# A change to a kernel

A Trainium2 kernel in raw Bass. Each change is traced through the code before it is run; then its result is given, and at the end why.

## The inputs

From the reference program:

~~~python
kernel_name = 'mk_xattn_seq_d2_seqx_r4_ddf4c1'
~~~

The reference program's inputs, by name, type and shape:

~~~text
x: float32 [4, 512, 256]
ctx_768: float32 [4, 1601, 192]
L0_xattn_Wq1: float32 [256, 1024]
L0_xattn_Wk1: float32 [256, 1024]
L0_xattn_Wv1: float32 [256, 1024]
L0_xattn_Wo1: float32 [1024, 256]
L0_xattn_bo1: float32 [256]
L0_xattn_Wq2: float32 [256, 1024]
L0_xattn_Wk2: float32 [192, 1024]
L0_xattn_Wv2: float32 [192, 1024]
L0_xattn_Wo2: float32 [1024, 256]
L0_xattn_bo2: float32 [256]
L0_xattn_Wp: float32 [256, 2048]
L0_xattn_bp: float32 [2048]
L0_xattn_Wf: float32 [1024, 256]
L0_xattn_bf: float32 [256]
L0_xattn_g1: float32 [256]
L0_xattn_b1: float32 [256]
L0_xattn_g2: float32 [256]
L0_xattn_b2: float32 [256]
L0_xattn_g3: float32 [256]
L0_xattn_b3: float32 [256]
L1_xattn_sq_w: float32 [256, 256]
L1_xattn_sk_w: float32 [256, 256]
L1_xattn_sv_w: float32 [256, 256]
L1_xattn_so_w: float32 [256, 256]
L1_xattn_so_b: float32 [256]
L1_xattn_cq_w: float32 [256, 256]
L1_xattn_ck_w: float32 [192, 256]
L1_xattn_cv_w: float32 [192, 256]
L1_xattn_co_w: float32 [256, 256]
L1_xattn_co_b: float32 [256]
L1_xattn_n1_g: float32 [256]
L1_xattn_n1_b: float32 [256]
L1_xattn_n2_g: float32 [256]
L1_xattn_n2_b: float32 [256]
L1_xattn_n3_g: float32 [256]
L1_xattn_n3_b: float32 [256]
L1_xattn_n4_g: float32 [256]
L1_xattn_n4_b: float32 [256]
L1_xattn_f1_w1: float32 [256, 1024]
L1_xattn_f1_b1: float32 [1024]
L1_xattn_f1_w2: float32 [1024, 256]
L1_xattn_f1_b2: float32 [256]
L1_xattn_f2_w1: float32 [256, 1024]
L1_xattn_f2_b1: float32 [1024]
L1_xattn_f2_w2: float32 [1024, 256]
L1_xattn_f2_b2: float32 [256]
~~~

## The kernel

This version passes the check below. Parts that the changes do not touch are left out, as marked.

~~~python
from contextlib import ExitStack
import concourse.bass as bass
from concourse import mybir
F32 = mybir.dt.float32
F32R = mybir.dt.float32r
ALU = mybir.AluOpType
ACT = mybir.ActivationFunctionType
AX = mybir.AxisListType
P = 128
B = 4
NQ = 512
DIM = 256
KT = DIM // P
# ... lines 14 to 16 left out
SC = 1601
SCP = SC + 1
HEADS = 16
FF = 1024
FT = FF // P
EPS = 1e-5
BANK = 512
class Attention:
    def __init__(self, name, layer, keys, cross):
        self.name, self.layer, self.keys, self.cross = name, layer, keys, cross
# ... lines 27 to 31 left out
        self.NG = B * self.groups_b
        self.kp = keys + keys % 2
        self.NC = -(-keys // P)
        self.NCP = -(-self.NC // 2)
        self.U = self.NCP * self.G
        self.scale = self.dh ** -0.5
        self.NB = -(-keys // BANK)
        self.blk = keys if self.NB == 1 else 402
        self.block_at = [0] if self.NB == 1 else [0, 400, 800, keys - 402]
        self.rows = self.inner // self.groups_b
    def chunk_rows(self, c):
        return min(P, self.keys - c * P)
    def pair(self, cp):
        return [c for c in (2 * cp, 2 * cp + 1) if c < self.NC]
SELF0 = Attention("self0", 0, NQ, False)
CROSS0 = Attention("cross0", 0, SC, True)
SELF1 = Attention("self1", 1, NQ, False)
CROSS1 = Attention("cross1", 1, SC, True)
VECTORS = [("L0_xattn_bo1", 2), ("L0_xattn_bo2", 2), ("L0_xattn_bp", 16), ("L0_xattn_bf", 2),
           ("L0_xattn_g1", 2), ("L0_xattn_b1", 2), ("L0_xattn_g2", 2), ("L0_xattn_b2", 2),
           ("L0_xattn_g3", 2), ("L0_xattn_b3", 2), ("L1_xattn_so_b", 2), ("L1_xattn_co_b", 2),
           ("L1_xattn_n1_g", 2), ("L1_xattn_n1_b", 2), ("L1_xattn_n2_g", 2), ("L1_xattn_n2_b", 2),
           ("L1_xattn_n3_g", 2), ("L1_xattn_n3_b", 2), ("L1_xattn_n4_g", 2), ("L1_xattn_n4_b", 2),
           ("L1_xattn_f1_b1", 8), ("L1_xattn_f1_b2", 2), ("L1_xattn_f2_b1", 8), ("L1_xattn_f2_b2", 2)]
VEC_AT, _n = {}, 0
for _name, _w in VECTORS:
    VEC_AT[_name] = _n
    _n += _w
NVEC = _n
def words(ap):
    return ap.bitcast(F32) if ap.dtype == F32R else ap
class Program:
    def __init__(self, nc, ins, out, keep):
        self.nc, self.ins, self.out, self.keep = nc, ins, out, keep
        self.phase_sems, self.old_sems, self.handles, self.old_handles = ExitStack(), ExitStack(), [], []
        def dram(name, shape, dt):
            return nc.dram_tensor(name, shape, dt, kind="Internal").ap()
        self.x = dram("x_scratch", [B, P, KT, NQ], F32)
        self.q, self.k, self.v, self.o = {}, {}, {}, {}
        for a in (SELF0, CROSS0, SELF1, CROSS1):
            self.q[a.name] = [dram(f"q_{p}_{a.name}", [a.NG, a.rows, NQ], F32) for p in ("hi", "lo")]
# ... lines 73 to 78 stand in the diff
        self.ident = self.sbuf("ident", [P, P], F32)
        self.den_pick = self.sbuf("den_pick", [P, 4], F32)
    def sbuf(self, name, shape, dt):
        return self.keep.enter_context(self.nc.sbuf_tensor(name, shape, dt))
    def sem(self, name):
        handle = self.phase_sems.enter_context(self.nc.semaphore(name))
        self.handles.append(handle)
        return handle
    def start_phase(self):
        self.old_sems.close()
        self.old_sems, self.old_handles = self.phase_sems, self.handles
        self.phase_sems, self.handles = ExitStack(), []
    def clear_old(self, pool):
        for handle in self.old_handles:
            pool.sem_clear(handle)
    def vcol(self, name, t):
        at = VEC_AT[name] + t
        return self.vec[:, at:at + 1]
def setup_phase(pr):
    nc = pr.nc
    pr.start_phase()
    vec_loaded, const_step = pr.sem("vec_loaded"), pr.sem("const_step")
    with ExitStack() as st:
        block = st.enter_context(nc.Block())
        @block.sync
        def _(sp):
            sp.dma_start(pr.vec[:], pr.ins["vec"]).then_inc(vec_loaded, 16)
            sp.wait_ge(vec_loaded, 16)
        @block.gpsimd
        def _(pool):
            nc.gpsimd.memset(pr.ones[:], 1.0)
            nc.gpsimd.memset(pr.mean_ones[:], 1.0 / DIM)
            nc.gpsimd.memset(pr.ident[:], 0.0).then_inc(const_step, 1)
            nc.gpsimd.memset(pr.den_pick[:], 0.0).then_inc(const_step, 1)
            pool.wait_ge(const_step, 2)
            nc.gpsimd.affine_select(out=pr.ident[:], in_=pr.ident[:], compare_op=ALU.not_equal, fill=1.0,
                                    base=0, pattern=[[-1, P]], channel_multiplier=1).then_inc(const_step, 1)
            nc.gpsimd.affine_select(out=pr.den_pick[:], in_=pr.den_pick[:], compare_op=ALU.not_equal, fill=1.0,
                                    base=-16, pattern=[[-32, 4]], channel_multiplier=1).then_inc(const_step, 1)
            pool.wait_ge(const_step, 4)
def project_phase(pr, name, after=None, ff=None, attn=None, x_in=None, x_out=None):
# ... lines 120 to 124 left out
    cross = a is not None and a.cross
    qt = a.inner // P if attn else 0
    kcols = ([(0, NQ)] if not cross else [(0, 402), (402, 400), (802, 400), (1202, 400)]) if attn else []
    vhalf = a.inner // min(a.inner, BANK) if attn else 0
    vw = a.inner // vhalf if attn else 0
    NV = a.NC if attn else 0
    AHEAD = {("mean", 0), ("var", 0), ("scale", 0), ("shift", 0), ("after", 0), ("after", 1), ("residual", 0)}
    prologue = [("after", 0), ("after", 1), ("residual", 0)] * bool(after)
    prologue += [("mean", 0), ("var", 0), ("scale", 0), ("shift", 0)]
    qs = [("q", m) for m in range(qt)]
    ks = [("k", m) for m in range(qt * len(kcols))]
    vs = [("v", ch) for ch in range(NV)]
    kvs = sorted(ks + vs, key=lambda step: (step[1] + 0.5) / len(ks if step[0] == "k" else vs))
    gates = [("gate", m) for m in range(FT)] + [("gate_end", 0)]
    outs = [("out", m) for m in range(KT)]
    if ff and attn and cross:
        order = (gates[:1] + [("context", 0)] + gates[1:] + outs + [("after", 0), ("mean", 1), ("swap_x", 0)]
                 + ks[:2] + [("var", 1), ("after", 1)] + ks[2:4] + [("scale", 1)] + ks[4:6] + [("shift", 1)]
                 + ks[6:] + [("residual", 0)] + qs + [("mean", 0)] + vs[:3] + [("var", 0)] + vs[3:6]
                 + [("scale", 0)] + vs[6:8] + [("shift", 0)] + vs[8:])
    elif ff and attn:
        order = (gates + outs + [("after", 0), ("mean", 1), ("swap_x", 0), ("var", 1), ("after", 1),
                                 ("scale", 1), ("shift", 1), ("residual", 0)] + qs[:1] + [("mean", 0)] + qs[1:]
                 + ks[:1] + [("var", 0)] + ks[1:] + vs[:2] + [("scale", 0), ("shift", 0)] + vs[2:])
    elif attn and cross:
        order = ([("swap_x", 0)] + qs[:4] + [("context", 0)] + qs[4:] + [("after", 0), ("after", 1),
                 ("residual", 0)] + kvs[:2] + [("mean", 0)] + kvs[2:5] + [("var", 0)] + kvs[5:8] + [("scale", 0)]
                 + kvs[8:10] + [("shift", 0)] + kvs[10:])
    elif attn:
        order = ([("swap_x", 0)] + qs[:4] + [("mean", 0)] + qs[4:6] + [("var", 0)] + qs[6:] + kvs[:5]
                 + [("scale", 0)] + kvs[5:] + [("shift", 0)])
    else:
        order = gates + [("after", 0)] + outs + [("swap_x", 0), ("after", 1), ("residual", 0), ("mean", 0),
                                                 ("var", 0), ("scale", 0), ("shift", 0)]
# ... lines 159 to 166 left out
    NAB = 2 if after else 4
    NSPLIT = qt * (1 + len(kcols))
    SPL = 4
    VPL = 4 if cross and ff else 2
# ... lines 171 to 177 left out
    def sem(what):
        return pr.sem(f"{name}_{what}")
    w_raw = [sem(f"w_raw{s}") for s in range(5 + bool(ff) + geglu)]
    w_hi, w_split = sem("w_hi"), sem("w_split")
    x_loaded, o_loaded, x_stored = sem("x_loaded"), sem("o_loaded"), sem("x_stored")
    ctx_loaded, ctx_hi_done, ctx_split = sem("ctx_loaded"), sem("ctx_hi_done"), sem("ctx_split")
    d_tile, d_read, a_tile, a_read = sem("d_tile"), sem("d_read"), sem("a_tile"), sem("a_read")
    r_tile, r_read = sem("r_tile"), sem("r_read")
    HALVES = [slice(0, NQ // 2), slice(NQ // 2, NQ)]
    centred = sem("centred")
    squared, inverted, rooted, scaled = sem("squared"), sem("inverted"), sem("rooted"), sem("scaled")
    z_hi_done, z_done = sem("z_hi_done"), sem("z_done")
    u_hi, u_lo, hi_done = sem("u_hi"), sem("u_lo"), sem("hi_done")
    split_stored = [sem(f"split_stored{s}") for s in range(SPL)]
    pad_done = sem("pad_done")
    v_stored = [sem(f"v_stored{s}") for s in range(VPL)]
    with ExitStack() as st:
        def sb(what, shape, dt=F32):
            return st.enter_context(nc.sbuf_tensor(f"{name}_{what}", shape, dt))
# ... lines 197 to 230 left out
        ps = st.enter_context(nc.psum_tensor(f"{name}_ps", [P, 8, BANK], F32))
        pieces, split_by = [], {}
        for which, hi, lo, p, t, n in weights:
            src = pr.ins[which].rearrange("(t p) n -> p t n", p=p)
            for_context = cross and which in attn[4:6]
            step = 1 if for_context else max(1, 1024 // n)
# ... lines 237 to 254 left out
        block = st.enter_context(nc.Block())
        def product3(out, w, wsl, y, ysl, kts):
            n = 0
            for kt in range(kts):
                for wi, yi in ((0, 0), (0, 1), (1, 0)):
                    last = nc.tensor.matmul(out, w[wi][(slice(None), kt) + wsl], y[yi][(slice(None), kt) + ysl],
# ... lines 261 to 263 left out
        def product5(out, x_, xsl, y, ysl):
# ... lines 265 to 268 left out
            for n, (p_, r_) in enumerate(pairs):
                last = nc.tensor.matmul(out, p_[:, xsl], r_[:, ysl], start=(n == 0), stop=(n == 4))
# ... lines 271 to 277 left out
        def _(sp):
            def load_x(b):
                sp.dma_start(x_from[:], x_in[bass.ds(b, 1)].rearrange("b p t n -> (b p) t n")).then_inc(x_loaded, 16)
# ... lines 281 to 290 left out
            def store_split(b, step, d, scr, m, c0, w):
                n = split_no[step]
                sp.wait_ge(d_read, 1 + d_count(b, d) + 1)
# ... lines 294 to 296 left out
            def element(b, steps, more):
                d = ac = 0
                if after and more:
                    sp.wait_ge(r_read, KT * (b + 1))
                    load_x(b + 1)
                for kind, m in steps:
                    if kind == "swap_x":
                        if x_out is not None:
                            sp.wait_ge(d_read, 1 + d_count(b, d))
                            sp.dma_start(x_out[bass.ds(b, 1)].rearrange("b p t n -> (b p) t n"), x[:])\
                                .then_inc(x_stored, 16)
                        elif more:
                            sp.wait_ge(d_read, 1 + d_count(b, d))
                            load_x(b + 1)
                    elif (kind, m) == ("after", 1) and more > 1:
                        sp.wait_ge(r_tile, KT * (b + 2))
                        load_o(b + 2)
                    elif kind == "context":
                        if more:
                            sp.wait_ge(ctx_split, b + 1)
# ... lines 317 to 321 left out
                    elif kind == "v":
                        sp.wait_ge(a_read, 1 + b * NA + ac + vhalf)
                        r = a.chunk_rows(m)
                        dst = pr.v[a.name][bass.ds(b * a.groups_b, a.groups_b), 0:r, m, :]
# ... lines 326 to 357 left out
        def _(pool):
            pr.clear_old(pool)
            if attn and a.layer == 1:
                pad = v_sb[:].rearrange("p s (h m) -> p (s h) m", m=32)
                nc.gpsimd.memset(pad[:, :, 16:32], 0.0).then_inc(pad_done, 1)
                pool.wait_ge(pad_done, 1)
                nc.gpsimd.memset(pad[:, :, 16:17], 1.0).then_inc(pad_done, 1)
        @block.tensor
        def _(pe):
            def element(b, steps):
# ... lines 368 to 376 left out
                def statistic(src):
                    out = d_bank()
                    for kt in range(KT):
                        last = nc.tensor.matmul(out, pr.mean_ones[:], src[:, kt, :],
                                                start=(kt == 0), stop=(kt == KT - 1))
                    last.then_inc(d_tile, 1)
                for kind, m in steps:
# ... lines 384 to 403 left out
                    elif kind == "gate":
# ... lines 405 to 407 left out
                        g0 = FF * geglu + m * P
# ... lines 409 to 417 left out
                    elif kind in ("q", "k", "v"):
                        pe.wait_ge(w_split, len(pieces))
                        if kind == "q" or not cross:
                            pe.wait_ge(z_done, ln_no(last_ln(), b) + 1)
                            src = z[-1]
# ... lines 423 to 427 left out
                        elif kind == "k":
                            t, c0, w = k_place(m)
                            rows, cols, out = slice(t * P, (t + 1) * P), slice(c0, c0 + w), d_bank()[:, 0:w]
                            if cross:
                                last = product5(out, wk, rows, c, cols)
                            else:
                                last = product3(out, wk, (rows,), src, (cols,), KT)
                            last.then_inc(d_tile, 1)
                        else:
                            r = a.chunk_rows(m)
                            for hf in range(vhalf):
                                rows, cols = slice(m * P, m * P + r), slice(hf * vw, (hf + 1) * vw)
                                out = a_bank()[0:r, 0:vw]
                                if cross:
                                    last = product5(out, c, rows, wv, cols)
# ... lines 443 to 627 left out
def attend_phase(pr, name, a):
    nc = pr.nc
    pr.start_phase()
    G, M, NC, NCP, U, NG, KP, NB, S = a.G, a.M, a.NC, a.NCP, a.U, a.NG, a.kp, a.NB, a.keys
    wide = a.layer == 0
    SLOTS = 3 if a.cross else 4
    RC = SLOTS
    IH = 4 * NB
    NI = IH * G
# ... lines 637 to 639 left out
    E = NC * G
    MXB, SCB = (3, 3) if a.cross else (4, 2)
# ... lines 642 to 654 left out
    if wide and NCP > 2:
        RECIP_AT = [DEN_AT + 2 + k for k in range(4)]
        DIVIDE_AT = RECIP_AT[3] + 1
    elif wide:
        RECIP_AT, DIVIDE_AT = [DEN_AT + 2, DEN_AT + 4, DEN_AT + 4, DEN_AT + 5], DEN_AT + 5
    else:
        DIVIDE_AT = DEN_AT + 2
    HIGH_AT = DIVIDE_AT + 1
# ... lines 663 to 670 left out
    def sem(what):
        return pr.sem(f"{name}_{what}")
    loaded = [sem(f"loaded{r}") for r in range(SLOTS)]
    loaded2 = [sem(f"loaded_second{r}") for r in range(SLOTS)]
    zeros_set, first_zeros, ones_set = sem("zeros_set"), sem("first_zeros"), sem("ones_set")
    item_done, item_read, max_done = sem("item_done"), sem("item_read"), sem("max_done")
    row_done, row_copied = sem("row_done"), sem("row_copied")
    st_done, exp_done, pv_done, pv_copied = sem("st_done"), sem("exp_done"), sem("pv_done"), sem("pv_copied")
    pool_sum, dve_sum, merged = sem("pool_sum"), sem("dve_sum"), sem("merged")
    den_done, den_copied, inverted, divided = sem("den_done"), sem("den_copied"), sem("inverted"), sem("divided")
    spread = sem("spread")
    aux_read = den_copied if wide else divided
    o_hi_done, o_lo_done = sem("o_hi_done"), sem("o_lo_done")
    o_stored = [sem(f"o_stored{s}") for s in range(SLOTS)]
    with ExitStack() as st:
        def sb(what, shape, dt=F32):
            return st.enter_context(nc.sbuf_tensor(f"{name}_{what}", shape, dt))
        MR = 64 if wide else 96
        ROWS = 65 if wide else P
        kst = [sb(f"k_stack{r}", [P, G, KP], F32R) for r in range(SLOTS)]
        qst = [sb(f"q_stack{r}", [P, G, NQ], F32R) for r in range(SLOTS)]
# ... lines 692 to 694 left out
        prob = sb("prob", [P, RC, G, 2, BANK])
        blk_max = sb("blk_max", [P, SLOTS, G, 4, NB])
        row_max = sb("row_max", [P, SLOTS, G, 4, 1]) if NB > 1 else blk_max
# ... lines 698 to 700 left out
        if wide:
            den = sb("den", [P, SLOTS, NQ])
        else:
            inv_cols = sb("inv_cols", [P, SLOTS, 4 * G])
        o_full = sb("o_full", [P, SLOTS, NQ])
        o_hi, o_lo = sb("o_hi", [P, SLOTS, NQ], F32R), sb("o_lo", [P, SLOTS, NQ], F32R)
        mx = st.enter_context(nc.psum_tensor(f"{name}_mx", [P, MXB, BANK], F32))
        sc = st.enter_context(nc.psum_tensor(f"{name}_sc", [P, SCB, BANK], F32))
        pv = st.enter_context(nc.psum_tensor(f"{name}_pv", [P, BANK], F32))
        aux = st.enter_context(nc.psum_tensor(f"{name}_aux", [P, BANK], F32))
        block = st.enter_context(nc.Block())
# ... lines 712 to 732 left out
        def _(sp):
            def load(q, c):
                r, one = c % SLOTS, bass.ds(SLOTS * q + c, 1)
                k_hi, k_lo = (t[one].rearrange("g (h r) s -> r (g h) s", h=G) for t in pr.k[a.name])
                q_hi, q_lo = (t[one].rearrange("g (h r) s -> r (g h) s", h=G) for t in pr.q[a.name])
                if wide:
                    moves = [(kst[r][0:64], k_hi), (kst[r][64:128], k_lo), (qst[r][0:64], q_hi),
                             (qst[r][64:128], q_hi), (k2[r][0:64], k_hi), (q2[r][0:64], q_lo)]
                else:
                    moves = [(kst[r][16 * n:16 * n + 16], (k_hi, k_lo)[n % 2]) for n in range(4)]
                    moves += [(qst[r][16 * n:16 * n + 16], (q_hi, q_lo)[n // 2]) for n in range(4)]
                vs = pr.v[a.name][one].rearrange("g p c m -> (g p) c m")
                full = S // P
                moves.append((v[r][:, 0:full, :], vs[:, 0:full, :]))
                if full < NC:
                    rows = a.chunk_rows(full)
                    moves.append((v[r][0:rows, full:NC, :], vs[0:rows, full:NC, :]))
                assert len(moves) == NLOAD + NLOAD2
                for m, (dst, src) in enumerate(moves):
                    sp.dma_start(words(dst), src).then_inc(loaded[r] if m < NLOAD else loaded2[r], 16)
            def store(q, c):
                r, i = c % SLOTS, SLOTS * q + c
                sp.wait_ge(o_lo_done, i + 1)
                for dst, src in zip(pr.o[a.name], (o_hi, o_lo)):
                    sp.dma_start(dst[bass.ds(i, 1)].rearrange("i p n -> (i p) n"), words(src[:, r, :]))\
                        .then_inc(o_stored[r], 16)
            def main(q, c, n):
                if n != 0:
                    sp.wait_ge(pv_done, (SLOTS * q + c) * NC)
                if n is None or n + SLOTS - 1 < NG:
                    load(q, c + SLOTS - 1)
                if exists(n, LOW_AT // U):
                    store(q, c - LOW_AT // U)
            for stored in o_stored:
                sp.sem_inc(stored, 1)
            for g in range(SLOTS - 1):
                load(0, g)
            groups(sp, main, SLOTS - 1)
            for g in range(NG - LOW_AT // U, NG):
                store(g // SLOTS, g % SLOTS)
            for r in range(SLOTS):
                sp.wait_ge(o_stored[r], 1 + 32 * len(range(r, NG, SLOTS)))
        @block.gpsimd
        def _(pool):
            pr.clear_old(pool)
            for r in range(SLOTS):
                if not wide and r == 0:
                    pool.wait_ge(first_zeros, 2)
                elif not wide:
                    nc.gpsimd.memset(kst[r][64:P].bitcast(F32), 0.0).then_inc(zeros_set, 1)
                    nc.gpsimd.memset(qst[r][64:P].bitcast(F32), 0.0).then_inc(zeros_set, 1)
                    pool.wait_ge(zeros_set, 2 * r)
                nc.gpsimd.memset(k2[r][MR:MR + 1].bitcast(F32), 1.0).then_inc(ones_set, 1)
                pool.wait_ge(ones_set, r + 1)
            def main(q, c, n):
                i = SLOTS * q + c
                for m, (cp, h) in enumerate(pool_sums):
                    pool.wait_ge(exp_done, i * E + chunk_step(cp, h + 1, 0))
                    if cp == 1:
                        if n != 0:
                            pool.wait_ge(merged, (i - 1) * G + h + 1)
                        other = prob_of(c, 0, h)
                    else:
                        pool.wait_ge(pool_sum, i * len(pool_sums) + m - G + 1)
                        other = prob_sum[:, h]
                    nc.gpsimd.tensor_tensor(prob_sum[:, h], prob_of(c, cp, h), other, ALU.add)\
                        .then_inc(pool_sum, 1)
                    if NCP == 2:
                        pool.wait_ge(pool_sum, i * len(pool_sums) + m + 1)
                        if n != 0:
                            pool.wait_ge(den_done, i)
                        nc.gpsimd.tensor_tensor(chunk_sum[:, h, :], prob_sum[:, h, 0, :], prob_sum[:, h, 1, :],
                                                ALU.add).then_inc(merged, 1)
            if wide:
                groups(pool, main, 1)
        @block.tensor
        def _(pe):
            def item(q, c, n, m):
# ... lines 811 to 813 left out
                rows = P if wide else 96
                h, t, at = m // IH, m % IH // NB, a.block_at[m % NB]
                if not (n == 0 and m < MXB):
                    pe.wait_ge(item_read, i * NI + m - MXB + 1)
                nc.tensor.matmul(mx[:, (c * NI + m) % MXB, 0:a.blk], qst[r][0:rows, h, t * P:(t + 1) * P],
                                 kst[r][0:rows, h, at:at + a.blk], start=True, stop=True)\
                    .then_inc(item_done, 1)
            def row(q, c, h, n, dens):
                r, i = c % SLOTS, SLOTS * q + c
                if NB > 1:
                    pe.wait_ge(max_done, i * G + h + 1)
                else:
                    pe.wait_ge(item_read, i * NI + (h + 1) * IH)
# ... lines 827 to 830 left out
                for t in range(4):
                    last = nc.tensor.transpose(aux[0:1, t * P:(t + 1) * P], row_max[:, r, h, t], pr.ident[:])
                last.then_inc(row_done, 1)
            def scores(q, c, u, k, n):
                r, cp, h = c % SLOTS, u // G, u % G
                ch, e = 2 * cp + k, chunk_step(cp, h, k)
                rows, k0 = a.chunk_rows(ch), ch * P
                if not (n == 0 and e < SCB):
                    pe.wait_ge(exp_done, (SLOTS * q + c) * E + e - SCB + 1)
                out = sc[0:rows, (c * E + e) % SCB, :]
                if wide:
                    nc.tensor.matmul(out, kst[r][:, h, k0:k0 + rows], qst[r][:, h, :], start=True, stop=False)
                nc.tensor.matmul(out, k2[r][0:ROWS, h, k0:k0 + rows], q2[r][0:ROWS, h, :],
                                 start=not wide, stop=True).then_inc(st_done, 1)
            def values(q, c, j):
                r, i, cp = c % SLOTS, SLOTS * q + c, j // 2
                pe.wait_ge(exp_done, i * E + min(NC, 2 * cp + 2) * G)
                if j == 0 and not (isinstance(i, int) and i == 0):
                    pe.wait_ge(pv_copied, i)
                rows = a.chunk_rows(j)
                for h in range(G):
                    last = nc.tensor.matmul(pv[h * M:(h + 1) * M, :], v[r][0:rows, j, h * M:(h + 1) * M],
                                            prob_of(c, cp, h)[0:rows, j % 2, :],
                                            start=(j == 0), stop=(j == NC - 1))
                last.then_inc(pv_done, 1)
            def denominators(q, c, rows_before):
# ... lines 857 to 861 left out
                if wide:
                    pe.wait_ge(merged, (i + 1) * G)
                    for h in range(G):
                        last = nc.tensor.matmul(aux[h * M:(h + 1) * M, :], pr.ones[:, 0:M],
                                                chunk_sum[:, h, :], start=True, stop=True)
                else:
                    pe.wait_ge(pv_copied, i + 1)
                    for t in range(4):
                        last = nc.tensor.matmul(aux[:, t * G:(t + 1) * G], o_full[:, r, t * P:(t + 1) * P],
                                                pr.den_pick[:], start=True, stop=True)
                last.then_inc(den_done, 1)
            def spread_inverses(q, c):
                r = c % SLOTS
                pe.wait_ge(inverted, SLOTS * q + c + 1)
                for t in range(4):
                    for h in range(G):
                        of_rows = inv_cols[:, r, t * G + h:t * G + h + 1].to_broadcast([P, M])
                        last = nc.tensor.matmul(aux[h * M:(h + 1) * M, t * P:(t + 1) * P], of_rows, pr.ident[:],
                                                start=True, stop=True)
                last.then_inc(spread, 1)
# ... lines 882 to 923 left out
            drain([(value_at(j), lambda q, c, j=j: values(q, c, j)) for j in range(NC)]
# ... lines 925 to 927 left out
        def _(act):
# ... lines 929 to 933 left out
            def exps(q, c, u, known):
                i, cp, h = SLOTS * q + c, u // G, u % G
                back, cpb = -((cp - RC) // NCP), (cp - RC) % NCP
                if exists(known, back):
                    act.wait_ge(pv_done, (i - back) * NC + min(NC, 2 * cpb + 2))
# ... lines 939 to 944 left out
                for k, ch in enumerate(a.pair(cp)):
                    rows, e = a.chunk_rows(ch), chunk_step(cp, h, k)
                    act.wait_ge(st_done, i * E + e + 1)
                    nc.scalar.activation(prob_of(c, cp, h)[0:rows, k, :], sc[0:rows, (c * E + e) % SCB, :],
                                         ACT.Exp, scale=a.scale).then_inc(exp_done, 1)
            def raw_copy(q, c):
                i = SLOTS * q + c
                act.wait_ge(pv_done, (i + 1) * NC)
                nc.scalar.copy(o_full[:, c % SLOTS, :], pv[:]).then_inc(pv_copied, 1)
            def den_copy(q, c):
                i = SLOTS * q + c
                act.wait_ge(den_done, i + 1)
                nc.scalar.copy(den[:, c % SLOTS, :], aux[:]).then_inc(den_copied, 1)
            def high_part(q, c):
                i = SLOTS * q + c
                act.wait_ge(divided, i + 1)
                if not (isinstance(i, int) and i < SLOTS):
                    act.wait_ge(o_stored[c % SLOTS], 1 + 32 * (q + c // SLOTS))
                nc.scalar.copy(o_hi[:, c % SLOTS, :], o_full[:, c % SLOTS, :]).then_inc(o_hi_done, 1)
# ... lines 964 to 981 left out
        def _(dve):
            def items(q, c, done, until):
                r, i = c % SLOTS, SLOTS * q + c
                for n in range(done, until):
                    h, t, nb = n // IH, n % IH // NB, n % NB
                    dve.wait_ge(item_done, i * NI + n + 1)
                    nc.vector.reduce_max(blk_max[:, r, h, t, nb:nb + 1], mx[:, (c * NI + n) % MXB, 0:a.blk], AX.X)\
                        .then_inc(item_read, 1)
                    if NB > 1 and n % IH == IH - 1:
                        dve.wait_ge(item_read, i * NI + n + 1)
                        nc.vector.reduce_max(row_max[:, r, h, :, 0], blk_max[:, r, h], AX.X)\
                            .then_inc(max_done, 1)
            def last_sums(q, c):
                i = SLOTS * q + c
                for n, (cp, h) in enumerate(dve_sums):
                    rows = a.chunk_rows(2 * cp)
                    dve.wait_ge(exp_done, i * E + chunk_step(cp, h + 1, 0))
                    dve.wait_ge(pool_sum, i * len(pool_sums) + len(pool_sums) - G + h + 1)
                    nc.vector.tensor_tensor(prob_sum[0:rows, h, 0, :], prob_sum[0:rows, h, 0, :],
                                            prob_of(c, cp, h)[0:rows, 0, :], ALU.add).then_inc(dve_sum, 1)
# ... lines 1002 to 1010 left out
            def invert(q, c, k):
                dve.wait_ge(den_copied, SLOTS * q + c + 1)
                piece = den[:, c % SLOTS, k * PIECE:(k + 1) * PIECE]
                nc.vector.reciprocal(piece, piece).then_inc(inverted, 1)
            def invert_columns(q, c):
                dve.wait_ge(den_done, SLOTS * q + c + 1)
                nc.vector.reciprocal(inv_cols[:, c % SLOTS, :], aux[:, 0:4 * G]).then_inc(inverted, 1)
            def divide(q, c):
                i = SLOTS * q + c
                if wide:
                    dve.wait_ge(inverted, 4 * (i + 1))
                    inv = den[:, c % SLOTS, :]
                else:
                    dve.wait_ge(spread, i + 1)
                    inv = aux[:]
                dve.wait_ge(pv_copied, i + 1)
                nc.vector.tensor_tensor(o_full[:, c % SLOTS, :], o_full[:, c % SLOTS, :], inv, ALU.mult)\
                    .then_inc(divided, 1)
            def low_part(q, c):
                i = SLOTS * q + c
                dve.wait_ge(o_hi_done, i + 1)
                if not (isinstance(i, int) and i < SLOTS):
                    dve.wait_ge(o_stored[c % SLOTS], 1 + 32 * (q + c // SLOTS))
                nc.vector.tensor_tensor(o_lo[:, c % SLOTS, :], o_full[:, c % SLOTS, :],
                                        o_hi[:, c % SLOTS, :].bitcast(F32), ALU.subtract).then_inc(o_lo_done, 1)
            steps = [(U, last_sums), (MERGE_AT, merge)] * bool(dve_sums)
            if wide:
                steps += [(at, lambda q, c, k=k: invert(q, c, k)) for k, at in enumerate(RECIP_AT)]
            else:
                steps += [(INVERT_AT, invert_columns)]
            steps += [(DIVIDE_AT, divide), (LOW_AT, low_part)]
            def main(q, c, n):
                done = 0
                for u in range(U):
                    extra = [(step, late(u, at)) for at, step in steps if late(u, at) and exists(n, late(u, at))]
                    until = items_until(u)
                    if not wide and extra and extra[0][0] is not low_part:
                        step, back = extra.pop(0)
                        step(q, c - back)
                    while extra or (done < until and n != NG - 1):
                        if done < until and n != NG - 1:
                            items(q, c + 1, done, done + 1)
                            done += 1
                        if extra:
                            step, back = extra.pop(0)
                            step(q, c - back)
            if not wide:
                for t in (kst[0], qst[0]):
                    nc.vector.memset(t[64:P].bitcast(F32), 0.0).then_inc(first_zeros, 1)
# ... lines 1060 to 1065 stand in the diff
        w0, w1 = "L0_xattn_", "L1_xattn_"
        setup_phase(pr)
        project_phase(pr, "p0", x_in=ins["x"],
                      attn=(SELF0, w0 + "g1", w0 + "b1", w0 + "Wq1", w0 + "Wk1", w0 + "Wv1"))
        attend_phase(pr, "a0", SELF0)
        project_phase(pr, "p1", x_in=ins["x"], x_out=pr.x, after=(SELF0, w0 + "Wo1", w0 + "bo1"),
                      attn=(CROSS0, w0 + "g2", w0 + "b2", w0 + "Wq2", w0 + "Wk2", w0 + "Wv2"))
        attend_phase(pr, "a1", CROSS0)
# ... lines 1074 to 1084 stand in the diff
            + ["L1_xattn_" + w for w in ("sq_w", "sk_w", "sv_w", "so_w", "cq_w", "ck_w", "cv_w", "co_w",
                                         "f1_w1", "f1_w2", "f2_w1", "f2_w2")])
def kernel(**inputs):
    import numpy as _np
    import concourse.bacc as _bacc
    from concourse import mybir as _mybir
    from concourse.bass_utils import run_bass_kernel_spmd as _run
    arr = {k: _np.asarray(v) for k, v in inputs.items()}
    def feature_major(t, p):
        return _np.ascontiguousarray(t.reshape(B, t.shape[1], -1, p).transpose(0, 3, 2, 1))
    arrays = {"x": feature_major(arr["x"], P)}
    twice = _np.r_[0:CTX, P:CTX]
    ctx = _np.zeros((B, SCP, CROWS), arr["ctx_768"].dtype)
    ctx[:, :SC] = arr["ctx_768"][:, :, twice]
    arrays["ctx"] = feature_major(ctx, P)
    arrays["vec"] = _np.ascontiguousarray(
        _np.concatenate([arr[n].reshape(w, P) for n, w in VECTORS]).T)
    for n in _WEIGHTS:
        w = arr[n]
        if n in ("L1_xattn_so_w", "L1_xattn_co_w"):
            wide = _np.zeros((HEADS, 32, DIM), w.dtype)
            wide[:, :16] = w.reshape(HEADS, 16, DIM)
            w = wide.reshape(HEADS * 32, DIM)
        if w.shape[0] == CTX:
# ... lines 1109 to 1111 left out
    ins = {n: nc.dram_tensor(n + "_in", t.shape, _mybir.dt.from_np(t.dtype), kind="ExternalInput").ap()
           for n, t in arrays.items()}
    out = nc.dram_tensor("out_x", (B, P, KT, NQ), F32, kind="ExternalOutput").ap()
# ... lines 1115 to 1117 left out
    return _np.ascontiguousarray(got.transpose(0, 3, 2, 1).reshape(B, NQ, DIM))
~~~

## The check

Each version is built for the chip and then run in the instruction-level simulator with its race detector on. The run must end, and the outputs must be finite and agree with the reference within bounds. A version can fail by a data race, a semaphore race, a deadlock, NaN or inf, wrong values, a read of memory that it has not written, or a refusal by the build. The simulator fills memory that was never written with NaN and refuses most reads of bytes that still belong to an earlier tile.

## Change 1, to the kernel above

~~~diff
--- before.py
+++ after.py
@@ -73,6 +73,8 @@
             self.k[a.name] = [dram(f"k_{p}_{a.name}", [a.NG, a.rows, a.kp], F32) for p in ("hi", "lo")]
             self.v[a.name] = dram(f"v_{a.name}", [a.NG, P, a.NC, P], F32)
             self.o[a.name] = [dram(f"o_{p}_{a.name}", [a.NG, P, NQ], F32) for p in ("hi", "lo")]
+        self.maxima = [dram(f"maxima{n}", [P, 32], F32) for n in range(2)]
+        self.inverse = [dram(f"inverse{n}", [4, NQ], F32) for n in range(2)]
         self.vec = self.sbuf("vectors", [P, NVEC], F32)
         self.ones = self.sbuf("ones", [P, P], F32)
         self.mean_ones = self.sbuf("mean_ones", [P, P], F32)
@@ -1060,6 +1062,286 @@
             items(0, 0, 0, NI)
             groups(dve, main, 1)
             drain(steps)
+def attend_narrow(pr, name, a):
+    nc = pr.nc
+    pr.start_phase()
+    NC, KP, S, NB, NG = a.NC, a.kp, a.keys, a.NB, a.NG
+    SLOTS = 3 if a.cross else 4
+    RC = 4
+    PAIRS = 2 * 4 * NB
+    NI = 2 * PAIRS
+    E = 4 * NC
+    MXB, SCB = 4, 3
+    LEAD = 4 if a.cross else 5
+    OS = 3
+    T = NG * NC
+    HALF = NQ // 2
+    LAST = a.chunk_rows(NC - 1)
+    NV = 1 + (LAST < P)
+    BACK = 1 if a.cross else 2
+    INVERT_AT = NC + 4 if a.cross else 2 * NC
+    HIGH_AT = NC + 10 if a.cross else 3 * NC
+    def pairs_by(tau):
+        return min(NG * PAIRS, -(-PAIRS * (NC + LEAD + tau + 1) // NC))
+    def sem(what):
+        return pr.sem(f"{name}_{what}")
+    loaded = [sem(f"loaded{s}") for s in range(SLOTS)]
+    v_loaded = [sem(f"v_loaded{s}") for s in range(SLOTS)]
+    fill_set, minus_set, filled, pad_set = sem("fill_set"), sem("minus_set"), sem("filled"), sem("pad_set")
+    item_done, item_read, max_done, turned = sem("item_done"), sem("item_read"), sem("max_done"), sem("turned")
+    max_stored, row_loaded = ([sem(f"{what}{n}") for n in range(2)] for what in ("max_stored", "row_loaded"))
+    st_done, exp_done, pv_done, pv_copied = sem("st_done"), sem("exp_done"), sem("pv_done"), sem("pv_copied")
+    den_loaded, inv_loaded = ([sem(f"{what}{s}") for s in range(OS)] for what in ("den_loaded", "inv_loaded"))
+    inverted, inv_stored, divided = sem("inverted"), sem("inv_stored"), sem("divided")
+    o_hi_done, o_lo_done = sem("o_hi_done"), sem("o_lo_done")
+    o_stored = [sem(f"o_stored{s}") for s in range(OS)]
+    with ExitStack() as st:
+        def sb(what, shape, dt=F32):
+            return st.enter_context(nc.sbuf_tensor(f"{name}_{what}", shape, dt))
+        kst = [sb(f"k_stack{s}", [P, 2, KP], F32R) for s in range(SLOTS)]
+        qst = [sb(f"q_stack{s}", [P, 2, NQ], F32R) for s in range(SLOTS)]
+        v = [sb(f"v{s}", [P, NC, P]) for s in range(SLOTS)]
+        prob = sb("prob", [P, RC, 4, BANK])
+        blk_max = sb("blk_max", [P, 2, 16, NB]) if NB > 1 else None
+        row_max = sb("row_max", [P, 2, 32])
+        row_turned = sb("row_turned", [P, 2, 32])
+        o_full = sb("o_full", [P, OS, NQ])
+        den, inv = sb("den", [P, OS, 16]), sb("inv", [P, OS, NQ])
+        o_hi, o_lo = sb("o_hi", [P, OS, NQ], F32R), sb("o_lo", [P, OS, NQ], F32R)
+        mx = st.enter_context(nc.psum_tensor(f"{name}_mx", [P, MXB, BANK], F32))
+        sc = st.enter_context(nc.psum_tensor(f"{name}_sc", [P, SCB, BANK], F32))
+        pv = st.enter_context(nc.psum_tensor(f"{name}_pv", [P, BANK], F32))
+        block = st.enter_context(nc.Block())
+        fill = prob[0:32].rearrange("p c h n -> p (c h n)")[:, 0:2 * KP].rearrange("p (j s) -> p j s", j=2)
+        def item_of(g):
+            i, m = divmod(g, NI)
+            j, m = divmod(m, NI // 2)
+            t, m = divmod(m, 2 * NB)
+            return i, j, t, m // 2, m % 2
+        @block.sync
+        def _(sp):
+            def load_kq(n):
+                s = n % SLOTS
+                if n >= SLOTS:
+                    sp.wait_ge(st_done, (n - SLOTS + 1) * E)
+                k_hi, k_lo = (t[n].rearrange("(j x) s -> x j s", j=2) for t in pr.k[a.name])
+                q_hi, q_lo = (t[n].rearrange("(j x) s -> x j s", j=2) for t in pr.q[a.name])
+                for part, (k_, q_) in enumerate(((k_hi, q_hi), (k_lo, q_hi), (k_hi, q_lo))):
+                    sp.dma_start(words(kst[s][part:P:4]), k_).then_inc(loaded[s], 16)
+                    sp.dma_start(words(qst[s][part:P:4]), q_).then_inc(loaded[s], 16)
+            def load_v(n):
+                s, vs, full = n % SLOTS, pr.v[a.name][n], NC - (LAST < P)
+                if n >= SLOTS:
+                    sp.wait_ge(pv_done, 2 * (n - SLOTS + 1) * NC)
+                sp.dma_start(v[s][:, 0:full, :], vs[:, 0:full, :]).then_inc(v_loaded[s], 16)
+                if full < NC:
+                    sp.dma_start(v[s][0:LAST, full:NC, :], vs[0:LAST, full:NC, :]).then_inc(v_loaded[s], 16)
+            def store_maxima(n):
+                sp.wait_ge(turned, n + 1)
+                if n >= 2:
+                    sp.wait_ge(row_loaded[n % 2], 16 * (n // 2))
+                sp.dma_start(pr.maxima[n % 2], row_turned[:, n % 2, :]).then_inc(max_stored[n % 2], 16)
+            def load_maxima(n):
+                sp.wait_ge(max_stored[n % 2], 16 * (n // 2 + 1))
+                dst = qst[n % SLOTS][63:P:64].rearrange("p j (t b i) -> p (j t) b i", t=4, b=4)
+                src = pr.maxima[n % 2].rearrange("(b x c) i -> x c b i", x=4, c=8)
+                sp.dma_start(words(dst), src[0:2]).then_inc(row_loaded[n % 2], 16)
+            def load_sums(n):
+                sp.wait_ge(pv_copied, n + 1)
+                sp.dma_start(den[:, n % OS, :], o_full[16:P:32, n % OS, :].rearrange("h (x i) -> h x i", x=32))\
+                    .then_inc(den_loaded[n % OS], 16)
+            def store_inverses(n):
+                sp.wait_ge(inverted, n + 1)
+                if n >= 2:
+                    sp.wait_ge(inv_loaded[(n - 2) % OS], 16 * ((n - 2) // OS + 1))
+                sp.dma_start(pr.inverse[n % 2].rearrange("h (x i) -> (h x) i", x=32), den[:, n % OS, :])\
+                    .then_inc(inv_stored, 16)
+            def load_inverses(n):
+                sp.wait_ge(inv_stored, 16 * (n + 1))
+                if n >= OS:
+                    sp.wait_ge(divided, n - OS + 1)
+                sp.dma_start(inv[:, n % OS, :], pr.inverse[n % 2].rearrange("(h u) n -> h u n", u=1)
+                             .to_broadcast([4, 32, NQ])).then_inc(inv_loaded[n % OS], 16)
+            def store(n):
+                sp.wait_ge(o_lo_done, n + 1)
+                for dst, src in zip(pr.o[a.name], (o_hi, o_lo)):
+                    sp.dma_start(dst[n], words(src[:, n % OS, :])).then_inc(o_stored[n % OS], 16)
+            def at(step, n):
+                if 0 <= n < NG:
+                    step(n)
+            for n in range(SLOTS - 1):
+                load_kq(n)
+                load_v(n)
+            store_maxima(0)
+            load_maxima(0)
+            for i in range(NG + BACK + 1):
+                if a.cross:
+                    at(load_kq, i + SLOTS - 1)
+                    at(load_sums, i - 1)
+                    at(load_v, i + SLOTS - 1)
+                    at(store_inverses, i - 1)
+                    at(load_inverses, i - 1)
+                    at(store_maxima, i + 1)
+                    at(load_maxima, i + 1)
+                    at(store, i - 1)
+                else:
+                    at(store_maxima, i + 1)
+                    at(store_inverses, i - 2)
+                    at(load_maxima, i + 1)
+                    at(load_inverses, i - 2)
+                    at(load_kq, i + SLOTS - 1)
+                    at(load_sums, i - 1)
+                    at(load_v, i + SLOTS - 1)
+                    at(store, i - 3)
+            for s in range(OS):
+                sp.wait_ge(o_stored[s], 32 * len(range(s, NG, OS)))
+        @block.gpsimd
+        def _(pool):
+            pr.clear_old(pool)
+            nc.gpsimd.memset(fill, 0.0).then_inc(fill_set, 1)
+            pool.wait_ge(fill_set, 1)
+            nc.gpsimd.memset(fill[0:2], -1.0).then_inc(minus_set, 1)
+            nc.gpsimd.memset(row_max[:], 0.0).then_inc(pad_set, 1)
+            def divide(i):
+                pool.wait_ge(pv_copied, i + 1)
+                pool.wait_ge(inv_loaded[i % OS], 16 * (i // OS + 1))
+                nc.gpsimd.tensor_tensor(o_full[:, i % OS, :], o_full[:, i % OS, :], inv[:, i % OS, :], ALU.mult)\
+                    .then_inc(divided, 1)
+            def low_part(i):
+                pool.wait_ge(o_hi_done, i + 1)
+                nc.gpsimd.tensor_tensor(o_lo[:, i % OS, :], o_full[:, i % OS, :],
+                                        o_hi[:, i % OS, :].bitcast(F32), ALU.subtract).then_inc(o_lo_done, 1)
+            for i in range(NG):
+                divide(i)
+                low_part(i)
+        @block.tensor
+        def _(pe):
+            def maxima(p0, p1):
+                for g in range(2 * p0, 2 * p1):
+                    i, j, t, nb, r = item_of(g)
+                    if g % NI == 0:
+                        pe.wait_ge(loaded[i % SLOTS], 16 * 6 * (i // SLOTS + 1))
+                    if g == 0:
+                        pe.wait_ge(filled, 16 * 5 * SLOTS)
+                    if g >= MXB:
+                        pe.wait_ge(item_read, g - MXB + 1)
+                    rows, at = slice(64 * r, 64 * r + 63), a.block_at[nb]
+                    nc.tensor.matmul(mx[:, g % MXB, 0:a.blk], qst[i % SLOTS][rows, j, t * P:(t + 1) * P],
+                                     kst[i % SLOTS][rows, j, at:at + a.blk], start=True, stop=True)\
+                        .then_inc(item_done, 1)
+            def scores(i, ch, j):
+                if ch == 0 and j == 0:
+                    pe.wait_ge(row_loaded[i % 2], 16 * (i // 2 + 1))
+                keys = a.chunk_rows(ch)
+                for r in range(2):
+                    e = i * E + 4 * ch + 2 * j + r
+                    if e >= SCB:
+                        pe.wait_ge(exp_done, e - SCB + 1)
+                    rows = slice(64 * r, 64 * r + 64)
+                    nc.tensor.matmul(sc[0:keys, e % SCB, :], kst[i % SLOTS][rows, j, ch * P:ch * P + keys],
+                                     qst[i % SLOTS][rows, j, :], start=True, stop=True).then_inc(st_done, 1)
+            def values(tau, half):
+                i, ch = divmod(tau, NC)
+                keys, cols = a.chunk_rows(ch), slice(half * HALF, (half + 1) * HALF)
+                if ch == 0:
+                    cols = slice(0, NQ)
+                    if half == 1:
+                        return
+                if ch == 0 and half == 0:
+                    pe.wait_ge(v_loaded[i % SLOTS], 16 * NV * (i // SLOTS + 1))
+                    if i:
+                        pe.wait_ge(pv_copied, i)
+                if half == 0:
+                    pe.wait_ge(exp_done, 4 * (tau + 1))
+                for h in range(4):
+                    last = nc.tensor.matmul(pv[32 * h:32 * h + 32, cols], v[i % SLOTS][0:keys, ch, 32 * h:32 * h + 32],
+                                            prob[0:keys, tau % RC, h, cols],
+                                            start=(ch == 0), stop=(ch == NC - 1 and half == 1))
+                last.then_inc(pv_done, 2 if ch == 0 else 1)
+            maxima(0, pairs_by(-1))
+            for tau in range(T):
+                i, ch = divmod(tau, NC)
+                p0, p1 = pairs_by(tau - 1), pairs_by(tau)
+                cut = p0 + (p1 - p0 + 1) // 2
+                scores(i, ch, 0)
+                maxima(p0, cut)
+                if tau:
+                    values(tau - 1, 0)
+                scores(i, ch, 1)
+                maxima(cut, p1)
+                if tau:
+                    values(tau - 1, 1)
+            values(T - 1, 0)
+            values(T - 1, 1)
+        @block.scalar
+        def _(act):
+            def fill_rows():
+                act.wait_ge(minus_set, 1)
+                for s in range(SLOTS):
+                    act.dma_start(words(kst[s][63:P:64]), fill[0:2]).then_inc(filled, 16)
+                    for r in range(2):
+                        zero = fill[2:17]
+                        act.dma_start(words(kst[s][64 * r + 3:64 * r + 60:4]), zero).then_inc(filled, 16)
+                        act.dma_start(words(qst[s][64 * r + 3:64 * r + 60:4]), zero[:, :, 0:NQ]).then_inc(filled, 16)
+                act.wait_ge(filled, 16 * 5 * SLOTS)
+            def raw_copy(i):
+                act.wait_ge(pv_done, 2 * (i + 1) * NC)
+                if i >= OS:
+                    act.wait_ge(o_lo_done, i - OS + 1)
+                nc.scalar.copy(o_full[:, i % OS, :], pv[:]).then_inc(pv_copied, 1)
+            def high_part(i):
+                act.wait_ge(divided, i + 1)
+                if i >= OS:
+                    act.wait_ge(o_stored[i % OS], 32 * (i // OS))
+                nc.scalar.copy(o_hi[:, i % OS, :], o_full[:, i % OS, :]).then_inc(o_hi_done, 1)
+            fill_rows()
+            for tau in range(T):
+                i, ch = divmod(tau, NC)
+                if ch == 1 and i:
+                    raw_copy(i - 1)
+                if tau >= HIGH_AT and (tau - HIGH_AT) % NC == 0:
+                    high_part((tau - HIGH_AT) // NC)
+                if tau >= RC:
+                    act.wait_ge(pv_done, 2 * (tau - RC + 1))
+                keys = a.chunk_rows(ch)
+                for m in range(4):
+                    e = 4 * tau + m
+                    act.wait_ge(st_done, e + 1)
+                    nc.scalar.activation(prob[0:keys, tau % RC, m, :], sc[0:keys, e % SCB, :],
+                                         ACT.Exp, scale=a.scale).then_inc(exp_done, 1)
+            raw_copy(NG - 1)
+            for i in range((T - 1 - HIGH_AT) // NC + 1, NG):
+                high_part(i)
+        @block.vector
+        def _(dve):
+            def turn(i):
+                dve.wait_ge(item_read, (i + 1) * NI)
+                if NB > 1:
+                    nc.vector.reduce_max(row_max[:, i % 2, 0:16], blk_max[:, i % 2], AX.X).then_inc(max_done, 1)
+                    dve.wait_ge(max_done, i + 1)
+                if i >= 2:
+                    dve.wait_ge(max_stored[i % 2], 16 * (i // 2))
+                nc.vector.transpose(row_turned[:, i % 2, :], row_max[:, i % 2, :]).then_inc(turned, 1)
+            def invert(i):
+                dve.wait_ge(den_loaded[i % OS], 16 * (i // OS + 1))
+                nc.vector.reciprocal(den[:, i % OS, :], den[:, i % OS, :]).then_inc(inverted, 1)
+            def blocks(g0, g1):
+                for g in range(g0, g1):
+                    i, j, t, nb, r = item_of(g)
+                    c = 8 * r + 4 * j + t
+                    dst = blk_max[:, i % 2, c, nb:nb + 1] if NB > 1 else row_max[:, i % 2, c:c + 1]
+                    dve.wait_ge(item_done, g + 1)
+                    nc.vector.reduce_max(dst, mx[:, g % MXB, 0:a.blk], AX.X).then_inc(item_read, 1)
+                    if g % NI == NI - 1:
+                        turn(i)
+            dve.wait_ge(pad_set, 1)
+            blocks(0, 2 * pairs_by(-1))
+            for tau in range(T):
+                if tau >= INVERT_AT and (tau - INVERT_AT) % NC == 0:
+                    invert((tau - INVERT_AT) // NC)
+                blocks(2 * pairs_by(tau - 1), 2 * pairs_by(tau))
+            for i in range((T - 1 - INVERT_AT) // NC + 1, NG):
+                invert(i)
 def build(nc, ins, out):
     with ExitStack() as keep:
         pr = Program(nc, ins, out, keep)
@@ -1074,11 +1356,11 @@
         project_phase(pr, "p2", x_in=pr.x, x_out=pr.x, after=(CROSS0, w0 + "Wo2", w0 + "bo2"),
                       ff=("geglu", w0 + "g3", w0 + "b3", w0 + "Wp", w0 + "bp", w0 + "Wf", w0 + "bf"),
                       attn=(SELF1, w1 + "n1_g", w1 + "n1_b", w1 + "sq_w", w1 + "sk_w", w1 + "sv_w"))
-        attend_phase(pr, "a2", SELF1)
+        attend_narrow(pr, "a2", SELF1)
         project_phase(pr, "p3", x_in=pr.x, x_out=pr.x, after=(SELF1, w1 + "so_w", w1 + "so_b"),
                       ff=("gelu", w1 + "n2_g", w1 + "n2_b", w1 + "f1_w1", w1 + "f1_b1", w1 + "f1_w2", w1 + "f1_b2"),
                       attn=(CROSS1, w1 + "n3_g", w1 + "n3_b", w1 + "cq_w", w1 + "ck_w", w1 + "cv_w"))
-        attend_phase(pr, "a3", CROSS1)
+        attend_narrow(pr, "a3", CROSS1)
         project_phase(pr, "p4", x_in=pr.x, x_out=out, after=(CROSS1, w1 + "co_w", w1 + "co_b"),
                       ff=("gelu", w1 + "n4_g", w1 + "n4_b", w1 + "f2_w1", w1 + "f2_b1", w1 + "f2_w2", w1 + "f2_b2"))
 _WEIGHTS = (["L0_xattn_" + w for w in ("Wq1", "Wk1", "Wv1", "Wo1", "Wq2", "Wk2", "Wv2", "Wo2", "Wp", "Wf")]
~~~

### Trace

1. Hunks, in order.
   - `Program` gains DRAM `maxima{0,1}` [128,32] and `inverse{0,1}` [4,512].
   - `attend_narrow` is new, with its own semaphores, `kst`/`qst`/`v` rings, `prob` [P,4,4,512], row-max, `den`/`inv` and output buffers, and PSUM `mx` 4 + `sc` 3 + `pv` 1 = 8 banks.
   - `build` calls it for a2 (SELF1: NC=4, NB=1, SLOTS=4) and a3 (CROSS1: NC=13, NB=4, SLOTS=3).
   - With 64 rows per group (4 heads of 16), NG=16.

2. Stack layout. `kst[s][part:P:4]` with part 0..2 writes partitions 0, 1, 2 mod 4, ending at 126. `64 * r + 3:64 * r + 60:4` is 15 partitions, 3..59 and 67..123, matching `fill[2:17]`. `63:P:64` is {63,127}, matching `fill[0:2]`. All 128 partitions of kst are therefore written, disjointly. qst lacks 63 and 127 until `load_maxima`. `maxima` reads `slice(64 * r, 64 * r + 63)`, stopping before them, and `scores` reads them only after `row_loaded`. No unwritten row is read.

3. Is `fill` overwritten while DMAs read it? It lies in `prob`: 2*1602=3204 of 8192 words. Pool zeroes it, waits on `fill_set`, writes -1 in two rows, and act waits on `minus_set`. Five DMAs per slot are issued, and act waits for `16 * 5 * SLOTS` before its first Exp. PE waits for the same total at g==0. Closed.

4. Arithmetic. Per head the product is k_hi q_hi + k_lo q_hi + k_hi q_lo - max. `x` 0..15 falls at partitions 0..63 (r=0), so head is 2j+r, which is the prob index 2j+r. The max column is c=8r+4j+t. The Trainium skill says VectorE transposes independent 32x32 blocks, so row_turned[32b+c, i] is the max for query t*128+32b+i. `"(b x c) i -> x c b i"` with `src[0:2]` gives x=r and c=4j+t, and the destination `(j t) b i` agrees. Cross blocks at 0, 400, 800 and 1199, of width 402, cover all 1601 keys. Rounding of the max in F32R cancels in the quotient.

5. PV groups. At ch 0 all 512 columns use start=True per head quadrant; later halves use start=False, so no second start clears another half's bits. stop appears only on the last half; the skill says `last_mm` has no observable effect. pv_done rises 2 at ch 0 and 1+1 later, so it is 2(tau+1) after tau. Exp at tau reuses slot tau%4 after `2 * (tau - RC + 1)`, which means tau-4 is finished. raw_copy waits for 2(i+1)NC; the next ch 0 waits for `pv_copied`. Closed.

6. PSUM banks. `mx` alternates row tiles, but bank parity equals r, so two row tiles never share a bank. In `sc`, e and e+3 share a bank across row tiles; `exp_done, e - SCB + 1` proves e was written and read first. No collision.

7. Does PE ever need a load that sync has not reached? Cross: pairs_by(-1)=ceil(32*17/13)=42, inside items 0 and 1, both preloaded. Item 2 starts at tau 9; sync issues `load_kq(2)` first at i=0. Item 1 finishes at tau 8, releasing store_maxima(1). At i=1, load_kq(3) waits for st_done 52 (tau 12), needed at tau 22. load_sums(0) waits for raw_copy at act tau 14. store_inverses(0) waits for DVE tau 17, whose earlier blocks need only item 2. store_maxima(2) waits for pair 96, tau 21; the row is needed at tau 26. store(0) waits for high_part at tau 23. No cycle.

8. Self: pairs_by(tau)=2(10+tau). The initial 18 pairs touch items 0..2, all preloaded. Item 4 begins at tau 7; load_kq(4) at i=1 follows turned 3 (tau 2) and st_done 16 (tau 3). At i=2, turned 4 comes at tau 6 and inverted 1 at DVE tau 8. load_kq(5) is then issued, needed at tau 11; load_maxima(3) is needed at tau 12. At i=3, invert(1) is at tau 12 and load_kq(6) is needed at tau 15. store(0) waits for high_part at tau 12. The pattern repeats without a cycle.

9. Tail. Self: T=64, inverts 0..13 run in the loop and 14, 15 after it; high parts 0..12, then 13..15. Sync runs i to 18, and store(15) falls at i=18. Cross: T=208, inverts 0..14 and high parts 0..14 in the loop, the rest after; store(15) falls at i=16. raw_copy(15) waits for o_lo_done 13, met by item 12. Counts balance.

10. Reuse. `row_turned` is rewritten after max_stored 16*(i//2). `maxima` DRAM waits for the load two earlier, and `inverse` likewise. `den` slot n-3 was read by a DMA that load_inverses(n-3) waited for. `inv` waits for divided n-2. `o_full` waits for o_lo_done, which follows the high copy, division and sums DMA. `o_lo` has no own wait, but o_hi_done follows act's o_stored wait. `load_maxima(n)` overwrites a row last read by scores n-SLOTS; sync's earlier load_kq(n) waited for that st_done. `v` waits for pv_done. Each ring semaphore is topped up only after its previous count was consumed.

11. Same-engine reads. DVE waits on item_read before turning and on max_done before the transpose; pad columns 16..31 come from Pool behind `pad_set`. Pool's low_part reads its own division through o_hi_done. Pool touches no PSUM operand.

12. Are the operands legal? Cross SBUF is about 38+12+20+32+24 KiB plus small tiles, well under 208 KiB. Matmul bases are 0 and 64; PV outputs start at 0/32/64/96. Strided partitions appear only in dim 0 of DMA patterns, not in compute operands. `load_sums` writes [128,16] from [4,32,16], and `load_inverses` [128,512] from [4,32,512]: element counts and order agree, though the ranks differ. The Trainium skill does not say whether the builder demands equal shapes. `then_inc(pv_done, 2)` on a matmul departs from increments of 1. These are residual build risks, not shown faults.

13. Forecast: no ordering or value fault was found. The riskiest access is the maximum DMAed into rows 63/127 of a live qst slot. It is closed by `pe.wait_ge(row_loaded[i % 2], 16 * (i // 2 + 1))` for the reader and by `sp.wait_ge(st_done, (n - SLOTS + 1) * E)` for reuse. A pass is expected, with a build refusal as the main alternative.

Verdict before the run: it passes the check (chance of passing: 75 in 100).

### Result

The version passed the check. It also gave the right result on a Trainium2 chip.

## Why change 1 passed

A near version failed with a data race:

~~~text
RaceCondition: Single-core race (core 0)
WRITE(o_hi_self1) without proper synchronization with prior op WRITE(o_hi_self1) that updates a2_o_stored0 to 176, but this WRITE only waited on a2_o_stored0 >= 160 since its last clear or decrement (64 increments before that are not counted). Both are SDMA packets (numbered per (queue, engine) ring, over the whole run, in the order their producers registered them): prior is packets on HWDGE queue of SP (qSPDynamicHW) engines 0,1,2,3,4,5,6,7,8,9,10,11,12,13,14,15 (#1460 on engine 0); current is packets on HWDGE queue of SP (qSPDynamicHW) engines 0,1,2,3,4,5,6,7,8,9,10,11,12,13,14,15 (#1462 on  [cut]
[cut]
~~~

From that version to this one:

~~~diff
--- before.py
+++ after.py
@@ -1177,9 +1177,7 @@
             for i in range(NG + BACK + 1):
                 if a.cross:
-                    if i:
-                        at(load_kq, i + SLOTS - 1)
+                    at(load_kq, i + SLOTS - 1)
                     at(load_sums, i - 1)
-                    if i:
-                        at(load_v, i + SLOTS - 1)
+                    at(load_v, i + SLOTS - 1)
                     at(store_inverses, i - 1)
                     at(load_inverses, i - 1)
@@ -1192,12 +1190,8 @@
                     at(load_maxima, i + 1)
                     at(load_inverses, i - 2)
-                    if i or SLOTS - 1 + i < SLOTS:
-                        at(load_kq, i + SLOTS - 1)
+                    at(load_kq, i + SLOTS - 1)
                     at(load_sums, i - 1)
-                    if i or SLOTS - 1 + i < SLOTS:
-                        at(load_v, i + SLOTS - 1)
+                    at(load_v, i + SLOTS - 1)
                     at(store, i - 3)
-            if not a.cross:
-                store(NG - 1)
             for s in range(OS):
                 sp.wait_ge(o_stored[s], 32 * len(range(s, NG, OS)))
~~~

The easiest place to break is the drain of the output pipeline. In the self branch the loop is `for i in range(NG + BACK + 1)` with NG=16 and BACK=2, so i runs to 18. `at(store, i - 3)` then stores items 0 to 15 once each, item 15 at i=18.

Slot 0 of `o_stored` serves items 0, 3, 6, 9, 12 and 15. That is six items with two DMAs of 16 each, 192 in all, which is the final wait `32 * len(range(s, NG, OS))`.

The near version added `if not a.cross: store(NG - 1)`, a second store of item 15. Its only wait, `o_lo_done` at 16, was already met. That chain runs through `high_part(15)`, which waited for 32*5=160. The first store's high DMA raises the count to 176, and the second writes the same `o_hi_self1` rows behind 160 only. The message gives exactly these two values; both writers sit on SP's queue.

The rule is in the message, and the Trainium skill agrees: two DMAs on one queue that write the same bytes are not ordered by the queue, and an awaited completion semaphore orders them. Both stores send the same bytes, so whether that version would give wrong values on a chip is not run. In the passing version each `o` row has one writer.

The trace in hindsight. The forecast was right. Step 9 decided it: the self loop runs "i to 18, and store(15) falls at i=18", so the drain is complete and nothing is stored twice. Step 10 closed the reuse of `o_lo` through act's `o_stored` wait, the same chain that yields the 160 in the message. The result settles the doubts left open in step 12: the unequal ranks in `load_sums` and `load_inverses`, and `then_inc(pv_done, 2)`, were accepted by the build and ran correctly on the chip.

To carry over. When a pipelined loop with lagged stages already runs extra trips to drain, count the last index of each stage: a separate tail store repeats a DMA write that no completion wait orders after the first.
